# Per-half pipelining of the last block's hidden layer and projection, with a reordered kernel tail

A Trainium2 kernel in raw Bass, reviewed for correctness before it was run.

## The reference

~~~python
import numpy as np
import jax
import jax.numpy as jnp
def _softmax(x, axis=-1):
    return jax.nn.softmax(x, axis=axis)
def _gelu(x):
    return jax.nn.gelu(x, approximate=True)
def _silu(x):
    return jax.nn.silu(x)
def _sigmoid(x):
    return jax.nn.sigmoid(x)
def _layernorm(x, axis=-1, eps=1e-05):
    m = jnp.mean(x, axis=axis, keepdims=True)
    v = jnp.var(x, axis=axis, keepdims=True)
    return (x - m) / jnp.sqrt(v + eps)
def _scatter_add(tgt, idx, src, axis=0):
    return tgt.at[idx].add(src)
def _segment_sum(src, seg, n):
    return jax.ops.segment_sum(src, seg, n)
kernel_name = 'mk_gnn_preln_d1_gnn_r8_25a263'
def setup_inputs(seed: int=0):
    np.random.seed(seed)
    _w = jnp.asarray
    def _rec_inputs():
        import jax
        import jax.numpy as jnp
        _gk = jax.random.key(seed)
        x = -0.0001006 + 1 * jax.random.normal(jax.random.fold_in(_gk, 1), (6250, 96), jnp.float32)
        _s = jax.random.randint(jax.random.fold_in(_gk, 2), (100000,), 0, 6250, jnp.int32)
        _d = jax.random.randint(jax.random.fold_in(_gk, 3), (100000,), 0, 6250, jnp.int32)
        _loop = jnp.arange(6250, dtype=jnp.int32)
        src = jnp.concatenate([_s, _d, _loop])
        dst = jnp.concatenate([_d, _s, _loop])
        _o = jnp.argsort(dst, stable=True)
        src = src[_o]
        dst = dst[_o]
        edge_attr_96 = -4.21973e-05 + 0.999841 * jax.random.normal(jax.random.fold_in(_gk, 12), (206250, 96), jnp.float32)
        return (x, src, dst, edge_attr_96)
    x, src, dst, edge_attr_96 = _rec_inputs()
    def _L0_gnn_setup():
        import jax, jax.numpy as jnp
        import numpy as np
        N_NODES = 6250
        N_EDGES = 100000
        EMB = 96
        HID = 2 * EMB
        key = jax.random.key(seed)
        ks = jax.random.split(key, 8)
        h = jax.random.normal(ks[0], (N_NODES, EMB), dtype=jnp.float32)
        edge_attr = jax.random.normal(ks[1], (N_EDGES, EMB), dtype=jnp.float32)
        src = jax.random.randint(ks[2], (N_EDGES,), 0, N_NODES, dtype=jnp.int32)
        dst = jax.random.randint(ks[3], (N_EDGES,), 0, N_NODES, dtype=jnp.int32)
        W1 = jax.random.normal(ks[4], (EMB, HID), dtype=jnp.float32) * (1.0 / np.sqrt(EMB))
        b1 = jnp.zeros((HID,), dtype=jnp.float32)
        W2 = jax.random.normal(ks[5], (HID, EMB), dtype=jnp.float32) * (1.0 / np.sqrt(HID))
        b2 = jnp.zeros((EMB,), dtype=jnp.float32)
        eps = jnp.zeros((1,), dtype=jnp.float32)
        return {'h': h, 'edge_attr': edge_attr, 'src': src, 'dst': dst, 'W1': W1, 'b1': b1, 'W2': W2, 'b2': b2, 'eps': eps}
    _L0_gnn_all = _L0_gnn_setup()
    _L0_gnn_in = {k: v for k, v in _L0_gnn_all.items() if k in ('W1', 'b1', 'W2', 'b2', 'eps')}
    del _L0_gnn_all
    return {'x': x, 'src': src, 'dst': dst, 'edge_attr_96': edge_attr_96, 'L0_gnn_W1': _L0_gnn_in['W1'], 'L0_gnn_b1': _L0_gnn_in['b1'], 'L0_gnn_W2': _L0_gnn_in['W2'], 'L0_gnn_b2': _L0_gnn_in['b2'], 'L0_gnn_eps': _L0_gnn_in['eps']}
def reference(x, src, dst, edge_attr_96, L0_gnn_W1, L0_gnn_b1, L0_gnn_W2, L0_gnn_b2, L0_gnn_eps):
    import jax
    import jax.numpy as jnp
    def _L0_gnn_ref(h, edge_attr, src, dst, W1, b1, W2, b2, eps):
        import jax, jax.numpy as jnp
        import numpy as np
        N_NODES = 6250
        N_EDGES = 100000
        EMB = 96
        HID = 2 * EMB
        m = h[src] + edge_attr
        aggr = jax.ops.segment_sum(m, dst, num_segments=N_NODES)
        hidden = jax.nn.relu(aggr @ W1 + b1)
        mlp_out = hidden @ W2 + b2
        out = (1.0 + eps[0]) * h + mlp_out
        return out
    h = jnp.maximum(_layernorm(x, axis=-1), 0.0)
    x = x + _L0_gnn_ref(h, edge_attr_96, src, dst, L0_gnn_W1, L0_gnn_b1, L0_gnn_W2, L0_gnn_b2, L0_gnn_eps)
    return x
_drawn_inputs = setup_inputs
def setup_inputs(seed=0):
    import zlib
    import numpy as np
    out = dict(_drawn_inputs(seed))
    spreads = {'L0_gnn_b1': (0.0, 0.8), 'L0_gnn_b2': (0.0, 0.8)}
    factors = {}
    for name, (base, spread) in spreads.items():
        noise = np.random.default_rng([zlib.crc32(name.encode()), seed]).standard_normal(out[name].shape)
        drawn = base * np.exp(spread * noise) if base else spread * noise
        out[name] = jnp.asarray(drawn.astype(out[name].dtype))
    for name, factor in factors.items():
        out[name] = (out[name] * factor).astype(out[name].dtype)
    return out
~~~

## The kernel before

This version passed the check below.

Parts that the change does not touch are left out, as marked.

~~~python
from contextlib import ExitStack
import concourse.bass as bass
from concourse import mybir
F32 = mybir.dt.float32
I32 = mybir.dt.int32
F16 = mybir.dt.float16
ALU = mybir.AluOpType
ACT = mybir.ActivationFunctionType
AX_X = mybir.AxisListType.X
P = 128
STEP = 32
TILE_NODES = 2
TPB = P // TILE_NODES
CHUNK = 16
CHUNKS = TPB // CHUNK
OCT = 8
OCTS = TPB // OCT
GROUP = 32
GROUPS = P // GROUP
GT = 9
SPLIT = 100
TURN = 3
OBS = 4
WINS = 3
WINDOW = P // STEP
SPREAD = 64
SCALE = 4096.0
EDGES_AFTER = 2
RELU_AFTER = 4
SLOTS_AFTER = (10, 2, 0, 6, 10, 8, 4, 9)
SLOTS_FIRST = 0
GATHERED = 4
ATTACHED = (14, 24, 34, 42)
TAIL_CUTS = (8, 18, 34)
FETCH_EVERY = 23
FETCH_PER = 3
ROWS_FROM = 4
ROWS_EVERY = 13
ROWS_PER = 3
STORE_LAG = 7
KEYS_AFTER = 24
DEVIATION_AT = (15, 24)
RES_FIRST = 36
RES_ROWS = 6
def build(nc, x, src, dst, edge, w1, b1, w2, b2, eps, out):
    N, C = x.shape
    E = src.shape[0]
    H = w1.shape[1] // C
    NT = -(-N // P)
    NM = NT - GATHERED
    NLAST = N - (NT - 1) * P
    ZW = NT * TILE_NODES
    SAMPLES = -(-E // STEP)
    PAIRS = -(-NT // 2)
    MPAIRS = -(-NM // 2)
    GE = P * GT
    ELAST = E - GE
    GCOLS = PAIRS * 2 * GROUPS
    SPLITS = GCOLS // SPLIT
    FULL = E // STEP
    assert SPLITS * SPLIT == GCOLS and SPLIT <= P
    SLOT_CUTS = [sum(SLOTS_AFTER[:o]) for o in range(OCTS + 1)]
    assert SLOT_CUTS[OCTS] == NT
    assert ZW % 2 == 0 and NT <= SPREAD and len(ATTACHED) == GATHERED and not any(a % 2 for a in ATTACHED) and ATTACHED[-1] <= NM - 3
    DP = 126
    CLEAR = 96
    DW = 1632
    DK = DW // STEP
    DREST = E - DP * DW
    assert 0 < DREST < DW and DW % STEP == 0 and P * DK >= SAMPLES + WINDOW
    LASTROW = SAMPLES
    MAXR = -(-SAMPLES // 4) + 1
    HALF = 24
    FAR = 32767
    OUT_AT = P
    GATHERED_OUT_AT = 2 * P
    TURN_AT = 2 * P
    with ExitStack() as ctx:
        def sb(name, shape, dt=F32):
            return ctx.enter_context(nc.sbuf_tensor(name, shape, dt))
        def pb(name, shape, dt=F32):
            return ctx.enter_context(nc.psum_tensor(name, shape, dt))
        def sem(name):
            return ctx.enter_context(nc.semaphore(name))
        keys_dram = nc.dram_tensor("packed_keys", [P * DK, STEP * 2], I32).ap()
        h_dram = nc.dram_tensor("h_rows", [NT * P, C], F32).ap()
        x_sb = sb("x_sb", [P, NT, C])
        hl = sb("hl", [P, NT, 2 * C], F16)
        adj_home = sb("adj", [P, 2, NT, P], F16)
        adj = [adj_home[:, k, :, :] for k in range(2)]
        edge_home = sb("edges", [P, TURN, GROUPS, GT, C])
        edges = [edge_home[:, k, :, :, :] for k in range(TURN)]
        dst_sb = [sb(f"dst{k}", [P, GROUPS, GT], I32) for k in range(TURN)]
        gather_home = sb("gathered_edges", [P, 2, GROUPS, GT, C])
        gathered = [gather_home[:, k, :, :, :] for k in range(2)]
        gather_dst = [sb(f"gather_dst{k}", [P, GROUPS, GT], I32) for k in range(2)]
# ... lines 97 to 113 left out
        D = scratch[0][:, 0:DW + 1]
        S = scratch[1][:, 0:DW]
# ... lines 116 to 120 left out
        CONSTS_AT = 6 * NT + 2 * GCOLS
# ... lines 122 to 128 left out
        SH = PAIRS + 1
# ... lines 130 to 177 left out
        gbase = sb("gbase", [P, GCOLS])
        w1_sb = sb("w1_sb", [C, H, C])
        w2_sb = sb("w2_sb", [C + 1, H, C])
        b1_sb = sb("b1_sb", [C, H])
        eps_sb = sb("eps_sb", [P, 1])
        agg = sb("agg", [P, C])
        aggT = sb("aggT", [C, P])
        hid = sb("hid", [C + 1, H, P])
        ob = [sb(f"ob{k}", [P, C]) for k in range(OBS)]
        gather_agg = sb("gather_agg", [P, C])
# ... lines 188 to 193 left out
        agg_ps = [pb(f"agg_ps{k}", [P, 512]) for k in range(2)]
        mlp_ps = pb("mlp_ps", [P, 512])
        key_ps = pb("key_ps", [P, 512])
        x_clear = sem("x_clear")
        d_clear = sem("d_clear")
        s_clear = sem("s_clear")
        d_in = sem("d_in")
        s_in = sem("s_in")
        x_in = [sem(f"x_in{k}") for k in range(2)]
        w_in = sem("w_in")
        split_ready = sem("split_ready")
        words_ready = sem("words_ready")
        lows_ready = sem("lows_ready")
        keys_stored = sem("keys_stored")
        iotas = sem("iotas")
        consts = sem("consts")
        bases_ready = sem("bases_ready")
        link_done = sem("vector_chain")
        sample_hot = sem("sample_hot")
        hist_done = sem("hist_done")
        hist_ready = sem("hist_ready")
        total_done = sem("total_done")
        total_ready = sem("total_ready")
        falls_ready = sem("falls_ready")
        falls_done = sem("falls_done")
        keep_ready = sem("keep_ready")
        cnt_done = sem("cnt_done")
        row_ready = sem("row_ready")
        picked_ready = sem("picked_ready")
        spread_done = sem("spread_done")
        tab_ready = sem("tab_ready")
        group_rows_done = sem("group_rows_done")
        group_rows_ready = sem("group_rows_ready")
        group_ids_in = [sem(f"group_ids_in{k}") for k in range(SPLITS)]
        group_start_ready = sem("group_start_ready")
        starts_turned = sem("starts_turned")
        need_ready = sem("need_ready")
        spread_read = sem("spread_read")
        steps_ready = sem("steps_ready")
        var_ready = sem("var_ready")
        std_ready = sem("std_ready")
        norm_ready = sem("norm_ready")
        h_ready = sem("h_ready")
        h_stored = sem("h_stored")
        high_ready = sem("high_ready")
        hl_ready = sem("hl_ready")
        eps_ready = sem("eps_ready")
        res_ready = sem("res_ready")
        falls_clear = sem("falls_clear")
        win_in = [sem(f"win_in{k}") for k in range(WINS)]
        keys_ready = sem("keys_ready")
        turned = sem("turned")
        key_read = sem("key_read")
        z_ready = sem("z_ready")
        oct_done = sem("oct_done")
        oct_read = sem("oct_read")
        edges_in = [sem(f"edges_in{k}") for k in range(TURN)]
        ids_in = [sem(f"ids_in{k}") for k in range(TURN)]
        rel_ready = sem("rel_ready")
        hot_ready = sem("hot_ready")
        narrow_ready = sem("narrow_ready")
        edges_done = sem("edges_done")
        agg_done = sem("agg_done")
        sums_ready = sem("sums_ready")
        aggT_done = sem("aggT_done")
        aggT_ready = sem("aggT_ready")
        hid_done = sem("hid_done")
        hid_ready = sem("hid_ready")
        out_done = sem("out_done")
        out_ready = sem("out_ready")
        out_stored = [sem(f"out_stored{k}") for k in range(OBS)]
        gather_in = [sem(f"gather_in{k}") for k in range(2)]
        gather_ids_in = [sem(f"gather_ids_in{k}") for k in range(2)]
        gather_done = [sem(f"gather_done{k}") for k in range(2)]
        gather_rel = sem("gather_rel")
        gather_hot = sem("gather_hot")
        gather_summed = sem("gather_summed")
        gather_agg_read = sem("gather_agg_read")
        gather_aggT_done = sem("gather_aggT_done")
        gather_aggT_ready = sem("gather_aggT_ready")
        gather_hid_done = sem("gather_hid_done")
        gather_hid_ready = sem("gather_hid_ready")
        gather_out_done = sem("gather_out_done")
        gather_out_ready = sem("gather_out_ready")
        gather_stored = sem("gather_stored")
        g_start = sem("g_start")
        g_row = sem("g_row_chain")
        g_win_in = [sem(f"g_win_in{q}") for q in range(PAIRS)]
        g_keys = sem("g_keys_ready")
        g_turned = sem("g_turned")
        g_key_read = sem("g_key_read")
        g_ids_in = sem("g_ids_in")
        g_edges_in = sem("g_edges_in")
        g_rel = sem("g_rel_chain")
        g_hot = sem("g_hot_ready")
        g_edges_done = sem("g_edges_done")
        g_z = sem("g_z_ready")
        g_oct_done = sem("g_oct_done")
        g_oct_read = sem("g_oct_read")
        g_slots_done = sem("g_slots_done")
        g_sums = sem("g_sums_ready")
        g_aggT_done = sem("g_aggT_done")
        g_aggT = sem("g_aggT_ready")
        g_hid_done = sem("g_hid_done")
        g_hid = sem("g_hid_ready")
        g_out_done = sem("g_out_done")
        g_out_ready = sem("g_out_ready")
        g_stored = sem("g_out_stored")
        ROWS = [slice(0, HALF), slice(HALF, NT)]
        THIRDS = [slice(0, 16), slice(16, 32), slice(32, NT)]
        RES = [(RES_FIRST, NT)] + [(t, t + RES_ROWS) for t in range(0, RES_FIRST, RES_ROWS)]
        def all_stored(engine):
            for k in range(OBS):
                engine.wait_ge(out_stored[k], 16 * len(range(k, NM, OBS)))
            engine.wait_ge(gather_stored, 16 * GATHERED)
        def edges_after(b):
            return EDGES_AFTER if b else 1
        def attached(b):
            return ATTACHED.index(b) if b in ATTACHED else None
        def gathered_buffer(j):
            return (j + 1) % 2
        def edge_rows(b):
            return edges[b % TURN]
        block = ctx.enter_context(nc.Block())
        @block.sync
        def _(sp):
            sp.dma_start(D[0:CLEAR, :], bass.AP(dst.tensor, 0, [[DW, CLEAR], [1, DW + 1]])).then_inc(d_in, 16)
            sp.wait_ge(d_clear, 1)
            sp.dma_start(D[CLEAR:DP, :], bass.AP(dst.tensor, CLEAR * DW, [[DW, DP - CLEAR], [1, DW + 1]])).then_inc(d_in, 16)
            sp.dma_start(D[DP:DP + 1, 0:DREST], dst[DP * DW:E].rearrange("(o k) -> o k", o=1)).then_inc(d_in, 16)
            sp.dma_start(S[0:CLEAR, :], src[0:CLEAR * DW].rearrange("(p k) -> p k", k=DW)).then_inc(s_in, 16)
# ... lines 325 to 333 left out
            sp.dma_start(keys_dram.rearrange("(p k) e -> p (k e)", p=P), packed.rearrange("p e two -> p (e two)")).then_inc(keys_stored, 16)
            with nc.allow_non_contiguous_dma(reason="bias of 192 values to columns"):
                sp.dma_start(b1_sb[:, :], b1.rearrange("(j c) -> c j", c=C)).then_inc(w_in, 16)
            sp.dma_start(w1_sb[:, :, :], w1.rearrange("k (j c) -> k j c", c=C)).then_inc(w_in, 16)
            sp.dma_start(w2_sb[0:C, :, :], w2.rearrange("(j k) c -> k j c", k=C)).then_inc(w_in, 16)
            sp.dma_start(w2_sb[C:C + 1, 0, :], b2.rearrange("(o c) -> o c", o=1)).then_inc(w_in, 16)
            sp.dma_start(eps_sb[:, :], eps.partition_broadcast(P)).then_inc(w_in, 16)
            def load(b):
# ... lines 342 to 430 left out
        def _(pool):
# ... lines 432 to 496 left out
            ROW_OPS = 2
# ... lines 498 to 519 left out
        def _(v):
# ... lines 521 to 529 left out
            v.wait_ge(iotas, 8)
            nc.vector.memset(hid[C:C + 1, 0, :], 1.0)
            nc.vector.memset(gather_hid[C:C + 1, 0, :], 1.0)
            nc.vector.tensor_copy(iota_w[:, :], iota_i[:, 0:GROUP])
# ... lines 534 to 546 left out
            def moments(t0, t1):
                for t in range(t0, t1):
                    last = nc.vector.bn_stats(bn[:, t, :], x_sb[:, t, :])
                return last
            def variance(k):
                sl = THIRDS[k]
# ... lines 553 to 582 left out
            v.wait_ge(hist_done, 1)
            nc.vector.tensor_copy(hist[:, :], key_ps[:, 0:PAIRS]).then_inc(hist_ready, 1)
            nc.vector.scalar_tensor_tensor(packed[:, :, 0], D[:, 0:DW], float(SPREAD), packed[:, :, 0], ALU.mult, ALU.add).then_inc(words_ready, 1)
            v.wait_ge(total_done, 1)
            nc.vector.tensor_copy(total, key_ps[0:PAIRS, P:2 * P]).then_inc(total_ready, 1)
            v.wait_ge(x_in[0], 16)
            chain(moments(0, 16))
            variance(0)
            v.wait_ge(cnt_done, 1)
            chain(nc.vector.tensor_copy(cnt[:, :, :], mlp_ps[:, 0:2 * PAIRS].rearrange("p (a q) -> p a q", a=2)))
            chain(nc.vector.tensor_scalar(row[:, :], cnt[:, 0, :], 1.0, 0.0, ALU.subtract, ALU.max))
            nc.vector.tensor_copy(row_i[:, :], row[:, :]).then_inc(row_ready, 1)
# ... lines 595 to 608 left out
            v.wait_ge(spread_done, 1)
            nc.vector.tensor_copy(reach_row[:, :], key_ps[0:1, 2 * P:3 * P]).then_inc(spread_read, 1)
            chain(moments(26, 32))
            variance(1)
# ... lines 613 to 670 left out
            def keep_sorted():
                v.wait_ge(falls_done, 1)
                nc.vector.tensor_scalar(keep[:, :], mlp_ps[:, 2 * PAIRS:2 * PAIRS + 1], 0.0, None, ALU.is_equal).then_inc(keep_ready, 1)
            def relative(ids, at, buf, done, value):
                nc.vector.tensor_tensor(rel[buf][:, :, :], ids[:, :, :],
# ... lines 676 to 703 left out
            def finish(b):
                v.wait_ge(out_done, b + 1)
                if b < RES_FIRST:
                    v.wait_ge(res_ready, 2 + b // RES_ROWS)
                if b >= OBS:
                    v.wait_ge(out_stored[b % OBS], 16 * (b // OBS))
                nc.vector.tensor_tensor(ob[b % OBS][:, :], x_sb[:, b, :], mlp_ps[:, OUT_AT:OUT_AT + C], ALU.add).then_inc(out_ready, 1)
            def gathered_hots(j):
                k = gathered_buffer(j)
# ... lines 713 to 718 left out
            def next_join(n):
                v.wait_ge(agg_done, n + 1)
                if n >= 1:
                    v.wait_ge(aggT_done, n)
                join(n % 2).then_inc(sums_ready, 1)
            def finish_gathered(j):
                v.wait_ge(gather_out_done, j + 1)
                if j >= 1:
                    v.wait_ge(gather_stored, 16 * j)
                nc.vector.tensor_tensor(gather_ob[:, :], x_sb[:, NM + j, :], mlp_ps[:, GATHERED_OUT_AT:GATHERED_OUT_AT + C], ALU.add).then_inc(gather_out_ready, 1)
            for b in range(NM):
                if b == 1:
# ... lines 731 to 780 left out
            REL_OPS = 4
            def general_block(b):
# ... lines 783 to 811 left out
                nc.vector.tensor_tensor(ob[0][:, :], x_sb[:, bass.ds(b, 1), :].rearrange("p o c -> p (o c)"),
                                        mlp_ps[:, OUT_AT:OUT_AT + C], ALU.add).then_inc(g_out_ready, 1)
            with v.If(passes > 1):
                all_stored(v)
# ... lines 816 to 818 left out
        def _(act):
            def copy_keys(out, first, tiles):
                return nc.scalar.activation(
                    out[:, :, 0:tiles, :],
                    key_ps[:, 0:2 * P].rearrange("p (a t o) -> p a t o", a=2, o=1)[:, :, first:first + tiles, :].broadcast_to([P, 2, tiles, 2]),
                    ACT.Copy)
            def next_keys(q):
# ... lines 826 to 836 left out
            def take_turned(to, at):
                return nc.scalar.activation(to[:, :], key_ps[0:C, at:at + P], ACT.Copy)
            def relu(to, at):
                for j in range(H):
                    last = nc.scalar.activation(to[0:C, j, :], key_ps[0:C, at + P * j:at + P * (j + 1)], ACT.Relu, bias=b1_sb[:, j:j + 1])
                return last
            act.wait_ge(split_ready, 1)
            nc.scalar.activation(packed_lo, S_lo.rearrange("p (e o) -> p e o", o=1).broadcast_to([P, DW, 2]), ACT.Copy).then_inc(lows_ready, 1)
# ... lines 845 to 851 left out
            act.wait_ge(falls_clear, 1)
            act.wait_ge(steps_ready, 1)
            nc.scalar.activation(steps.bitcast(F32), steps, ACT.Relu, scale=-1.0, accum_out=falls[:, 0:1]).then_inc(falls_ready, 1)
            for t in range(NT):
                if t in DEVIATION_AT:
                    deviation(DEVIATION_AT.index(t) + 1)
                for k in range(3):
                    if t == THIRDS[k].start:
                        act.wait_ge(norm_ready, k + 1)
                last = nc.scalar.activation(h_sb[:, t, :], x_sb[:, t, :], ACT.Relu, bias=shift[:, t:t + 1], scale=rstd[:, t:t + 1])
                if t + 1 == HALF:
                    last.then_inc(h_ready, 1)
                if t + 1 == KEYS_AFTER:
                    next_keys(0)
                if t + 1 == HALF:
                    high_part(0)
            last.then_inc(h_ready, 1)
            high_part(1)
            act.wait_ge(w_in, 16 * 5)
            def next_turned(n):
                act.wait_ge(aggT_done, n + 1)
                take_turned(aggT, TURN_AT).then_inc(aggT_ready, 1)
            def next_relu(n):
                act.wait_ge(hid_done, n + 1)
                if n >= 1:
                    act.wait_ge(out_done, n)
                relu(hid, TURN_AT).then_inc(hid_ready, 1)
            def next_hots(b):
                act.wait_ge(narrow_ready, b)
                if b >= 2:
                    act.wait_ge(edges_done, b - 1)
                if attached(b - 1) is not None:
                    act.wait_ge(gather_summed, attached(b - 1) + 1)
                nc.scalar.activation(hot[b % 2][:, :, :], hot16[:, :, :], ACT.Copy).then_inc(hot_ready, 1)
            for b in range(NM):
                here, behind = attached(b), attached(b - 1)
                for o in range(OCTS):
                    act.wait_ge(oct_done, b * OCTS + (o + 1))
                    read_octet(b % 2, o).then_inc(oct_read, 1)
                    if o == edges_after(b):
                        if b >= 2:
                            act.wait_ge(aggT_done, b - 1)
                        if b % 2 == 0 and b // 2 + 1 < MPAIRS:
                            next_keys(b // 2 + 1)
                        if behind is not None:
                            act.wait_ge(gather_aggT_done, behind + 1)
                            take_turned(gather_aggT, 0).then_inc(gather_aggT_ready, 1)
                        if b >= 2:
                            next_turned(b - 2)
                        if 1 <= b < NM - 1:
                            next_hots(b + 1)
                    if o == RELU_AFTER:
                        if b >= 2:
                            next_relu(b - 2)
                        if behind is not None:
                            act.wait_ge(gather_hid_done, behind + 1)
                            relu(gather_hid, 0).then_inc(gather_hid_ready, 1)
                        if here is not None:
                            act.wait_ge(gather_summed, here + 1)
                            take_gathered_sums(b % 2).then_inc(gather_agg_read, 1)
                if b == 0:
                    next_hots(1)
            for n in range(NM - 2, NM):
                next_turned(n)
                next_relu(n)
            act.wait_ge(need_ready, 1)
            passes = act.value_load(need_i[0:1, 3:4], min_val=1, max_val=MAXR)
            total_passes = act.alloc_register("scalar_passes")
            act.reg_mov(total_passes, 0)
            def general_block(b, half):
                with act.Fori(0, passes):
                    n = act.snap(total_passes, min_val=0, max_val=NT * MAXR)
                    act.wait_ge(g_turned, n + 1)
                    act.wait_ge(g_z, n * CHUNKS)
                    copy_keys(key2[0], TPB * half, TPB).then_inc(g_key_read, 1)
                    act.wait_ge(g_slots_done, n)
                    for o in range(OCTS):
                        act.wait_ge(g_oct_done, n * OCTS + (o + 1))
                        read_octet(0, o).then_inc(g_oct_read, 1)
                    act.reg_add(total_passes, total_passes, 1)
                act.wait_ge(g_aggT_done, b + 1)
                take_turned(aggT, TURN_AT).then_inc(g_aggT, 1)
                act.wait_ge(g_hid_done, b + 1)
                relu(hid, TURN_AT).then_inc(g_hid, 1)
            with act.If(passes > 1):
                all_stored(act)
                with act.Fori(0, PAIRS - 1) as q:
                    general_block(q * 2, 0)
                    general_block(q * 2 + 1, 1)
                general_block(NT - 1, 0)
        @block.tensor
        def _(pe):
            pe.wait_ge(consts, 1)
            pe.wait_ge(sample_hot, 1)
            for k in range(DK):
                last = nc.tensor.matmul(key_ps[:, 0:PAIRS], slo[:, k, :], shi[:, k, 0:PAIRS], start=(k == 0), stop=(k == DK - 1))
            last.then_inc(hist_done, 1)
            pe.wait_ge(hist_ready, 1)
            nc.tensor.matmul(key_ps[0:PAIRS, P:2 * P], hist[:, :], ones[:, :], start=True, stop=True).then_inc(total_done, 1)
            pe.wait_ge(total_ready, 1)
            for a, tri in ((0, below), (1, upto)):
                nc.tensor.matmul(mlp_ps[:, PAIRS * a:PAIRS * (a + 1)], tri, hist[:, :], start=True, stop=False)
                last = nc.tensor.matmul(mlp_ps[:, PAIRS * a:PAIRS * (a + 1)], total, below[0:PAIRS, 0:PAIRS], start=False, stop=True)
            last.then_inc(cnt_done, 1)
            pe.wait_ge(picked_ready, 1)
            for k in range(SPLITS):
                last = nc.tensor.matmul(agg_ps[0][0:SPLIT, k:k + 1], picked[:, 0, :, :].rearrange("p q k -> p (q k)")[:, SPLIT * k:SPLIT * (k + 1)], ones[:, 0:1],
                                        start=True, stop=True)
            last.then_inc(group_rows_done, 1)
            pe.wait_ge(picked_ready, 3)
            for a in range(2):
                nc.tensor.matmul(oct_ps[:, 0, 512 * a:512 * a + GCOLS], ones[:, :], picked[:, a, :, :].rearrange("p q k -> p (q k)"), start=True, stop=True)
            nc.tensor.transpose(key_ps[0:1, 2 * P:3 * P], reach1[:, :], ident[:, :]).then_inc(spread_done, 1)
            def turn_keys(k, w):
                nc.tensor.matmul(key_ps[:, 0:P], keyT[k][:, :], ident16[:, :], start=True, stop=True)
                return nc.tensor.matmul(key_ps[:, P:2 * P], win_lo[w], ident16[:, :], start=True, stop=True)
            def octet(o):
                for t in range(OCT):
                    at = OCT * (o % 2) + t
                    last = nc.tensor.matmul(oct_ps[:, o % 2, P * t:P * t + ZW], lo_hot[o // 2][:, at, :], z[o // 2][:, at, :], start=True, stop=True)
                return last
            def sum_edges(rows, hots, sums, fresh):
                for t in range(GT):
                    for g in range(GROUPS):
                        last = nc.tensor.matmul(sums[GROUP * g:GROUP * (g + 1), :], hots[:, g * GT + t, :], rows[:, g, t, :],
                                                start=fresh and t == 0, stop=False, skip_group_check=True)
                return last
            def sum_slots(buf, h0, h1):
                for h in range(h0, h1):
                    last = nc.tensor.matmul(agg_ps[buf][:, 0:2 * C], adj[buf][:, h, :], hl[:, h, :], start=False, stop=(h == NT - 1),
                                            skip_group_check=True)
                return last
            def turn_sums():
                return nc.tensor.transpose(key_ps[0:C, TURN_AT:TURN_AT + P], agg[:, :], ident[:, :])
            def turn_gathered():
                return nc.tensor.transpose(key_ps[0:C, 0:P], gather_agg[:, :], ident[:, :])
            def hidden(turned_sums, at):
                for j in range(H):
                    last = nc.tensor.matmul(key_ps[0:C, at + P * j:at + P * (j + 1)], w1_sb[:, j, :], turned_sums[:, :], start=True, stop=True)
                return last
            def project(hidden_values, at):
                for j in range(H):
                    last = nc.tensor.matmul(mlp_ps[:, at:at + C], hidden_values[0:C + 1 - j, j, :], w2_sb[0:C + 1 - j, j, :], start=(j == 0), stop=(j == H - 1))
                return last
            def next_keys(q):
                pe.wait_ge(keys_ready, q + 1)
# ... lines 998 to 1000 left out
            def turn_starts(k):
                pe.wait_ge(group_start_ready, k + 1)
                nc.tensor.transpose(agg_ps[1][0:1, SPLIT * k:SPLIT * (k + 1)], group_start[:, k:k + 1], ident[0:SPLIT, 0:SPLIT]).then_inc(starts_turned, 1)
            turn_starts(0)
            pe.wait_ge(spread_read, 1)
# ... lines 1006 to 1010 left out
            def next_turn(n):
# ... lines 1012 to 1014 left out
                turn_sums().then_inc(aggT_done, 1)
            def next_hidden(n):
                pe.wait_ge(aggT_ready, n + 1)
                hidden(aggT, TURN_AT).then_inc(hid_done, 1)
            def output_free(n):
                if n >= 1:
                    pe.wait_ge(out_ready, n)
                else:
                    pe.wait_ge(keep_ready, 1)
            def next_project(n):
                pe.wait_ge(hid_ready, n + 1)
                output_free(n)
                if attached(n) is not None:
                    pe.wait_ge(gather_out_ready, attached(n) + 1)
                project(hid, OUT_AT).then_inc(out_done, 1)
            pe.wait_ge(spread_read, 2 + SPLITS)
            for b in range(NM):
                here, behind = attached(b), attached(b - 1)
                for o in range(OCTS):
                    if o % 2 == 0:
                        pe.wait_ge(z_ready, b * CHUNKS + (o // 2 + 1))
                    if b >= 1 or o >= 2:
                        pe.wait_ge(oct_read, b * OCTS + (o - 1))
                    octet(o).then_inc(oct_done, 1)
                    if o == edges_after(b):
                        if b >= 3:
                            pe.wait_ge(hid_ready, b - 2)
                        if attached(b - 2) is not None:
                            pe.wait_ge(gather_hid_ready, attached(b - 2) + 1)
                        if b % 2 == 0 and b // 2 + 1 < MPAIRS:
                            next_keys(b // 2 + 1)
                        if behind is not None:
                            pe.wait_ge(gather_agg_read, behind + 1)
                            turn_gathered().then_inc(gather_aggT_done, 1)
                        if b >= 2:
                            next_turn(b - 2)
                        if here is not None:
                            k = gathered_buffer(here)
                            pe.wait_ge(gather_hot, here + 2)
                            pe.wait_ge(gather_done[k], (here // 2 + 1) * (16 * GROUPS * GT))
                            if here >= 1:
                                pe.wait_ge(gather_agg_read, here)
                            sum_edges(gathered[k], hot[1], agg_ps[b % 2][:, 2 * C:3 * C], True).then_inc(gather_summed, 1)
                        if b == 0:
                            pe.wait_ge(gather_hot, 1)
                        else:
                            pe.wait_ge(hot_ready, b)
                        pe.wait_ge(edges_in[b % TURN], (b // TURN + 1) * (16 * GROUPS))
                        sum_edges(edge_rows(b), hot[b % 2], agg_ps[b % 2][:, 0:C], here is None).then_inc(edges_done, 1)
                        if b % 2 == 0 and b // 2 + 1 < MPAIRS:
                            pe.wait_ge(key_read, b // 2 + 2)
                        if behind is not None:
                            pe.wait_ge(aggT_ready, b - 1)
                            pe.wait_ge(gather_aggT_ready, behind + 1)
                            hidden(gather_aggT, 0).then_inc(gather_hid_done, 1)
                        if b >= 2:
                            next_hidden(b - 2)
                        if attached(b - 2) is not None:
                            output_free(b - 3)
                            project(gather_hid, GATHERED_OUT_AT).then_inc(gather_out_done, 1)
                        if b >= 3:
                            next_project(b - 3)
                    if b >= 1 and SLOTS_AFTER[o]:
                        if o == SLOTS_FIRST:
                            pe.wait_ge(oct_read, b * OCTS)
                            if behind is not None:
                                pe.wait_ge(gather_agg_read, behind + 1)
                        if b == 1 and SLOT_CUTS[o] < HALF:
                            pe.wait_ge(hl_ready, 1 if SLOT_CUTS[o + 1] <= HALF else 2)
                        elif b == 1:
                            pe.wait_ge(hl_ready, 2)
                        last = sum_slots((b - 1) % 2, SLOT_CUTS[o], SLOT_CUTS[o + 1])
                        if SLOT_CUTS[o + 1] == NT:
                            last.then_inc(agg_done, 1)
                if b == 0:
                    pe.wait_ge(falls_ready, 1)
                    nc.tensor.matmul(mlp_ps[:, 2 * PAIRS:2 * PAIRS + 1], ones[0:DP + 1, :], falls[:, :], start=True, stop=True).then_inc(falls_done, 1)
            pe.wait_ge(oct_read, NM * OCTS)
            sum_slots((NM - 1) % 2, 0, TAIL_CUTS[0])
            next_turn(NM - 2)
            sum_slots((NM - 1) % 2, TAIL_CUTS[0], TAIL_CUTS[1])
            next_hidden(NM - 2)
            next_project(NM - 3)
            sum_slots((NM - 1) % 2, TAIL_CUTS[1], TAIL_CUTS[2])
            next_project(NM - 2)
            sum_slots((NM - 1) % 2, TAIL_CUTS[2], NT).then_inc(agg_done, 1)
            next_turn(NM - 1)
            next_hidden(NM - 1)
            next_project(NM - 1)
            pe.wait_ge(need_ready, 1)
            pe.wait_ge(g_start, 1)
            passes = pe.value_load(need_i[0:1, 3:4], min_val=1, max_val=MAXR)
            total_passes = pe.alloc_register("tensor_passes")
            pe.reg_mov(total_passes, 0)
            def general_block(b):
                pe.wait_ge(g_sums, b)
                nc.tensor.matmul(agg_ps[0][:, 0:2 * C], zeros[:, :], hl[:, 0, :], start=True, stop=False, skip_group_check=True)
                with pe.Fori(0, passes):
                    n = pe.snap(total_passes, min_val=0, max_val=NT * MAXR)
                    pe.wait_ge(g_keys, n + 1)
                    pe.wait_ge(g_key_read, n)
                    turn_keys(0, 0).then_inc(g_turned, 1)
                    pe.wait_ge(g_edges_in, (n + 1) * (16 * GROUPS))
                    pe.wait_ge(g_hot, n + 1)
                    sum_edges(edges[0], hot[0], agg_ps[0][:, 0:C], False).then_inc(g_edges_done, 1)
                    for o in range(OCTS):
                        if o % 2 == 0:
                            pe.wait_ge(g_z, n * CHUNKS + (o // 2 + 1))
                        pe.wait_ge(g_oct_read, n * OCTS + o)
                        octet(o).then_inc(g_oct_done, 1)
                    pe.wait_ge(g_oct_read, (n + 1) * OCTS)
                    sum_slots(0, 0, NT).then_inc(g_slots_done, 1)
                    pe.reg_add(total_passes, total_passes, 1)
                pe.wait_ge(g_sums, b + 1)
                turn_sums().then_inc(g_aggT_done, 1)
                pe.wait_ge(g_aggT, b + 1)
                hidden(aggT, TURN_AT).then_inc(g_hid_done, 1)
                pe.wait_ge(g_hid, b + 1)
                project(hid, OUT_AT).then_inc(g_out_done, 1)
            with pe.If(passes > 1):
                all_stored(pe)
                with pe.Fori(0, NT) as b:
                    general_block(b)
_INS = ["x", "src", "dst", "edge_attr_96", "L0_gnn_W1", "L0_gnn_b1", "L0_gnn_W2", "L0_gnn_b2", "L0_gnn_eps"]
def kernel(**inputs):
    import numpy as np
    import concourse.bacc as bacc
    from concourse.bass_utils import run_bass_kernel_spmd
    nc = bacc.Bacc("TRN2", target_bir_lowering=False, num_devices=1)
    arrays, args = {}, []
    for name in _INS:
        a = np.ascontiguousarray(inputs[name])
        arrays[f"in_{name}"] = a
        args.append(nc.dram_tensor(f"in_{name}", a.shape, mybir.dt.from_np(a.dtype), kind="ExternalInput").ap())
    out = nc.dram_tensor("out", inputs["x"].shape, F32, kind="ExternalOutput").ap()
    build(nc, *args, out)
    r = run_bass_kernel_spmd(nc, [arrays], core_ids=[0])
    return r.results[0]["out"]
~~~

## The change

The tail after the last main block is a serial chain: transpose, two hidden matmuls, two ReLUs, two projection matmuls. The change splits the chain by half of the hidden width, so that ScalarE applies ReLU to the first 96 hidden units as soon as their matmul ends and TensorE projects that half while the second is still in ReLU. Two new semaphores, `last_hid_done` and `last_hid_ready`, carry the per-half handshake. The remaining slot sums are issued in one run before the projection of block NM-2, so that the last aggregation is signalled earlier.

~~~diff
--- before.py
+++ after.py
@@ -30,9 +30,9 @@
 SLOTS_AFTER = (10, 2, 0, 6, 10, 8, 4, 9)
 SLOTS_FIRST = 0
 GATHERED = 4
 ATTACHED = (14, 24, 34, 42)
-TAIL_CUTS = (8, 18, 34)
+TAIL_CUTS = (8, 18)
 FETCH_EVERY = 23
 FETCH_PER = 3
 ROWS_FROM = 4
 ROWS_EVERY = 13
@@ -258,8 +258,10 @@
         aggT_done = sem("aggT_done")
         aggT_ready = sem("aggT_ready")
         hid_done = sem("hid_done")
         hid_ready = sem("hid_ready")
+        last_hid_done = sem("last_hid_done")
+        last_hid_ready = sem("last_hid_ready")
         out_done = sem("out_done")
         out_ready = sem("out_ready")
         out_stored = [sem(f"out_stored{k}") for k in range(OBS)]
         gather_in = [sem(f"gather_in{k}") for k in range(2)]
@@ -910,11 +912,15 @@
                             act.wait_ge(gather_summed, here + 1)
                             take_gathered_sums(b % 2).then_inc(gather_agg_read, 1)
                 if b == 0:
                     next_hots(1)
-            for n in range(NM - 2, NM):
-                next_turned(n)
-                next_relu(n)
+            next_turned(NM - 2)
+            next_relu(NM - 2)
+            next_turned(NM - 1)
+            act.wait_ge(out_done, NM - 1)
+            for j in range(H):
+                act.wait_ge(last_hid_done, j + 1)
+                nc.scalar.activation(hid[0:C, j, :], key_ps[0:C, TURN_AT + P * j:TURN_AT + P * (j + 1)], ACT.Relu, bias=b1_sb[:, j:j + 1]).then_inc(last_hid_ready, 1)
             act.wait_ge(need_ready, 1)
             passes = act.value_load(need_i[0:1, 3:4], min_val=1, max_val=MAXR)
             total_passes = act.alloc_register("scalar_passes")
             act.reg_mov(total_passes, 0)
@@ -1094,14 +1100,19 @@
             next_turn(NM - 2)
             sum_slots((NM - 1) % 2, TAIL_CUTS[0], TAIL_CUTS[1])
             next_hidden(NM - 2)
             next_project(NM - 3)
-            sum_slots((NM - 1) % 2, TAIL_CUTS[1], TAIL_CUTS[2])
+            sum_slots((NM - 1) % 2, TAIL_CUTS[1], NT).then_inc(agg_done, 1)
             next_project(NM - 2)
-            sum_slots((NM - 1) % 2, TAIL_CUTS[2], NT).then_inc(agg_done, 1)
             next_turn(NM - 1)
-            next_hidden(NM - 1)
-            next_project(NM - 1)
+            pe.wait_ge(aggT_ready, NM)
+            for j in range(H):
+                nc.tensor.matmul(key_ps[0:C, TURN_AT + P * j:TURN_AT + P * (j + 1)], w1_sb[:, j, :], aggT[:, :], start=True, stop=True).then_inc(last_hid_done, 1)
+            output_free(NM - 1)
+            for j in range(H):
+                pe.wait_ge(last_hid_ready, j + 1)
+                last = nc.tensor.matmul(mlp_ps[:, OUT_AT:OUT_AT + C], hid[0:C + 1 - j, j, :], w2_sb[0:C + 1 - j, j, :], start=(j == 0), stop=(j == H - 1))
+            last.then_inc(out_done, 1)
             pe.wait_ge(need_ready, 1)
             pe.wait_ge(g_start, 1)
             passes = pe.value_load(need_i[0:1, 3:4], min_val=1, max_val=MAXR)
             total_passes = pe.alloc_register("tensor_passes")
~~~

## The check

The check is the build for the chip, then a run in the instruction-level simulator with its race detector on. The run must end, and the outputs must be finite and agree with the reference within bounds. The ways it can end:

A. it passes
B. a data race: two accesses to the same memory (SBUF, PSUM or DRAM) that nothing orders, a PSUM bank conflict among them
C. a semaphore race: a wait that different increments can meet, or an increment or clear that is not ordered with a wait and can change what the wait sees
D. deadlock or hang: instructions wait on each other for ever, whether the build finds the cycle, the simulator stops, or the run times out
E. NaN or inf turns up in an output or on the way
F. wrong values: finite, but they differ from the reference by more than the check allows
G. a read of memory that was never written or still holds another tile's data, or an access out of bounds
H. the build refuses the kernel: no space, an operand or instruction that the hardware rules do not allow, or a check of the builder such as low-precision accumulation
I. the chip stops the program with an error

## The review, before the run

The sizes are N=6250, so NT=49, NM=45, C=96, H=2 and TURN_AT=256.

**Hidden halves in `key_ps` (highest risk).** `key_ps` is `[P, 512]` fp32, which is 2 KiB per partition, so it is exactly one PSUM bank.
- The new loop writes `key_ps[0:96, 256:384]` for j=0 and `key_ps[0:96, 384:512]` for j=1. Each matmul carries its own `.then_inc(last_hid_done, 1)`, and PE waits on nothing between them.
- ScalarE runs `act.wait_ge(last_hid_done, 1)` and then reads `key_ps[0:96, 256:384]`. That wait orders the read after matmul 0 only.
- Matmul 1 writes the same bank on the same quadrants (partitions 0–95). Nothing orders it against that read.
- The columns are disjoint, so no byte is shared. The Trainium skill's PSUM page says that collisions go by bank and 32-partition quadrant, and that disjoint columns still collide.
- Overlap in time is likely. Matmul 1 is queued directly behind matmul 0, while the read starts one semaphore hop after matmul 0 ends.

**How the old code treated this bank.** The old `hidden()` incremented `hid_done` only on its last matmul, so both writes were finished before `relu` read. Other waits in the loop make sense only as bank ordering:
- PE waits on `key_read` (a read of columns 0:256) before `hidden` writes columns 256:512.
- ScalarE waits on `aggT_done` before it reads the keys.
- `output_free(0)` waits on `keep_ready`, although that read touches column 50 of `mlp_ps` and the projection writes 128:224.

The new handshake drops this rule for `key_ps`.

**Second half.** ScalarE's read for j=1 waits on `last_hid_done >= 2`, and PE writes no more of `key_ps` in the main path after that. The j=0 projection writes `mlp_ps`, a different bank, while ScalarE reads `key_ps`. This is safe.

**`hid` in SBUF.** `act.wait_ge(out_done, NM - 1)` waits for the projection of block 43, the last reader of the old `hid`. PE then reads `hid[0:97, 0, :]` after `last_hid_ready >= 1`, while ScalarE writes `hid[0:96, 1, :]`. The slices are disjoint, and the row of ones at partition 96 is not rewritten.

**`aggT` and the transpose.** `next_project(NM - 2)` waits on `hid_ready >= 44` before `next_turn(NM - 1)` overwrites columns 256:384, so the ReLU of block 43 is done. `pe.wait_ge(aggT_ready, NM)` orders the ScalarE copy before matmul 0 reuses those columns.

**`mlp_ps`.** `output_free(NM - 1)` waits on `out_ready >= 44`, so VectorE has read block 43. `start=(j == 0)` and `stop=(j == H - 1)` keep one accumulation group, and no other matmul falls between its two halves. `out_done` still receives one increment and reaches 45 for `finish(44)`.

**Semaphore counts.** `last_hid_done` and `last_hid_ready` each get two increments, from one engine in order, and are waited on at 1 and 2. `hid_done` and `hid_ready` now end at 44, and no visible wait asks for 45. About 145 semaphores are declared, against the 256 on the core, of which some are reserved.

**Reordered slot sums.** Cuts 0, 8, 18 and 49 cover every slot once. `agg_done` still rises once, on the last matmul. Block 43's projection needs `out_ready >= 43` and `hid_ready >= 44`, and neither depends on the final join, so no cycle appears. The slot sums write `agg_ps[0]`, while the join of block 43 reads `agg_ps[1]`.

**Numerics and shapes.** The operands, the bias columns `b1_sb[:, j:j + 1]` and the accumulation order match the old helpers. No uninitialised read is introduced.

The place that deserves the least trust is the unguarded second hidden matmul beside the first ReLU read. It escapes only if the detector compares bytes instead of banks. A repair is to put the second half in another free bank, or to hold the first read until both matmuls end.

A 0.16, B 0.77, C 0.01, D 0.02, E 0.005, F 0.01, G 0.005, H 0.01, I 0.01

Forecast: B

## The result

The version failed with a data race.

~~~text
PsumBankConflict: PSUM bank conflict (core 0): Activation READ(key_ps) and the earlier PE WRITE(key_ps) both use PSUM bank 7, partitions 0-31, and nothing orders them: the earlier instruction is PE instruction #7202 and engine Activation is only synchronized with PE instructions through #7201. Two engines may not access one 2048-byte PSUM bank within the same 32-partition quadrant at the same time, reads included and whether or not their bytes overlap (here partitions 0-95 on PE and 0-95 on Activation): the bank is one single-ported RAM per partition and the hardware does not arbitrate. On trn2 the NEFF runs to completion and NRT reports TRAINIUM_NC_ERROR_TYPE_PSUM_COLLISION (NRT_EXEC_COMPLETED_WITH_ERR, code 1004), a colliding read can return corrupted data and a colliding Activation or DVE write is mostly dropped; measured for every pairing of a PE write, an Activation read or write and a DVE read or write in one block, clean across quadrants and across banks. Order the two with a semaphore wait, or put them on different banks. (neuron-cc's scheduler fences such pairs, in a pass concourse does not run; Tile serializes the accesses to each PSUM bank.)
Prior Instruction I-18310 :  PE Matmult out=[dt.float32@key_ps_set+384:[[512, 96], [1, 128]]] in=[dt.float32@aggT_set:[[128, 96], [1, 128]], dt.float32@w1_sb_set+96:[[192, 96], [1, 96]]] start_tensor_calc=True stop_tensor_calc=True tile_size=(128, 128) tile_position=(0, 0)  update:S[last_hid_done]++1
Current Instruction I-9837 : ACT Activation wait:S[last_hid_done]>=1 out=[dt.float32@hid_set:[[256, 96], [1, 128]]] in=[dt.float32@key_ps_set+256:[[512, 96], [1, 128]], dt.float32@b1_sb_set:[[2, 96], [1, 1]], 1, 0] func=ActivationFunctionType.Relu  update:S[last_hid_ready]++1
~~~

## The repair

A later version passed the same check. Against the failing version:

~~~diff
--- before.py
+++ after.py
@@ -308,18 +308,20 @@
             for k in range(OBS):
                 engine.wait_ge(out_stored[k], 16 * len(range(k, NM, OBS)))
             engine.wait_ge(gather_stored, 16 * GATHERED)
         def edges_after(b):
             return EDGES_AFTER if b else 1
         def attached(b):
             return ATTACHED.index(b) if b in ATTACHED else None
         def gathered_buffer(j):
             return (j + 1) % 2
+        def last_hidden(j):
+            return key_ps[0:C, TURN_AT:TURN_AT + P] if j == 0 else oct_ps[0:C, 0, 0:P]
         def edge_rows(b):
             return edges[b % TURN]
         block = ctx.enter_context(nc.Block())
         @block.sync
         def _(sp):
             sp.dma_start(D[0:CLEAR, :], bass.AP(dst.tensor, 0, [[DW, CLEAR], [1, DW + 1]])).then_inc(d_in, 16)
             sp.wait_ge(d_clear, 1)
             sp.dma_start(D[CLEAR:DP, :], bass.AP(dst.tensor, CLEAR * DW, [[DW, DP - CLEAR], [1, DW + 1]])).then_inc(d_in, 16)
             sp.dma_start(D[DP:DP + 1, 0:DREST], dst[DP * DW:E].rearrange("(o k) -> o k", o=1)).then_inc(d_in, 16)
@@ -913,19 +915,19 @@
                             take_gathered_sums(b % 2).then_inc(gather_agg_read, 1)
                 if b == 0:
                     next_hots(1)
             next_turned(NM - 2)
             next_relu(NM - 2)
             next_turned(NM - 1)
             act.wait_ge(out_done, NM - 1)
             for j in range(H):
                 act.wait_ge(last_hid_done, j + 1)
-                nc.scalar.activation(hid[0:C, j, :], key_ps[0:C, TURN_AT + P * j:TURN_AT + P * (j + 1)], ACT.Relu, bias=b1_sb[:, j:j + 1]).then_inc(last_hid_ready, 1)
+                nc.scalar.activation(hid[0:C, j, :], last_hidden(j), ACT.Relu, bias=b1_sb[:, j:j + 1]).then_inc(last_hid_ready, 1)
             act.wait_ge(need_ready, 1)
             passes = act.value_load(need_i[0:1, 3:4], min_val=1, max_val=MAXR)
             total_passes = act.alloc_register("scalar_passes")
             act.reg_mov(total_passes, 0)
             def general_block(b, half):
                 with act.Fori(0, passes):
                     n = act.snap(total_passes, min_val=0, max_val=NT * MAXR)
                     act.wait_ge(g_turned, n + 1)
                     act.wait_ge(g_z, n * CHUNKS)
@@ -1100,19 +1102,19 @@
             next_turn(NM - 2)
             sum_slots((NM - 1) % 2, TAIL_CUTS[0], TAIL_CUTS[1])
             next_hidden(NM - 2)
             next_project(NM - 3)
             sum_slots((NM - 1) % 2, TAIL_CUTS[1], NT).then_inc(agg_done, 1)
             next_project(NM - 2)
             next_turn(NM - 1)
             pe.wait_ge(aggT_ready, NM)
             for j in range(H):
-                nc.tensor.matmul(key_ps[0:C, TURN_AT + P * j:TURN_AT + P * (j + 1)], w1_sb[:, j, :], aggT[:, :], start=True, stop=True).then_inc(last_hid_done, 1)
+                nc.tensor.matmul(last_hidden(j), w1_sb[:, j, :], aggT[:, :], start=True, stop=True).then_inc(last_hid_done, 1)
             output_free(NM - 1)
             for j in range(H):
                 pe.wait_ge(last_hid_ready, j + 1)
                 last = nc.tensor.matmul(mlp_ps[:, OUT_AT:OUT_AT + C], hid[0:C + 1 - j, j, :], w2_sb[0:C + 1 - j, j, :], start=(j == 0), stop=(j == H - 1))
             last.then_inc(out_done, 1)
             pe.wait_ge(need_ready, 1)
             pe.wait_ge(g_start, 1)
             passes = pe.value_load(need_i[0:1, 3:4], min_val=1, max_val=MAXR)
             total_passes = pe.alloc_register("tensor_passes")
~~~

## Which parts matter

Each of these was run through the same check:

- only the part of the repair at lines 317 to 317 (from `def edge_rows(b):`) of the failing version: failed with a data race, as before
- the repair without its part at lines 922 to 922 (from `nc.scalar.activation(hid[0:C, j, :], key_ps[0:C, TURN_AT + P * j:TURN_`) of the failing version: gave wrong values ("output 0 (6250, 96): relative error 6.775e-02 (under 2e-2 is asked for); farthest at (5642, 61): -31.948280334472656 for -53.938758850097656")
- the repair without its part at lines 1109 to 1109 (from `nc.tensor.matmul(key_ps[0:C, TURN_AT + P * j:TURN_AT + P * (j + 1)], w`) of the failing version: failed with a data race, as before

## Why

The fault lies between two loops that the change added. On PE, each hidden matmul carries its own increment: `nc.tensor.matmul(key_ps[0:C, TURN_AT + P * j:TURN_AT + P * (j + 1)], w1_sb[:, j, :], aggT[:, :], start=True, stop=True).then_inc(last_hid_done, 1)`. On ScalarE, `act.wait_ge(last_hid_done, j + 1)` stands in front of each ReLU.

With `TURN_AT = 2 * P` = 256, the j=0 matmul writes columns 256:384 of `key_ps` and the j=1 matmul writes 384:512. PE waits on nothing between the two. The first increment releases the j=0 ReLU, which reads columns 256:384, while the j=1 matmul may still be writing.

The columns are disjoint, but `key_ps` is `[P, 512]` in fp32. That is 2048 bytes per partition, exactly one PSUM bank. Both accesses cover partitions 0-95, so they share three 32-partition quadrants of that bank.

The message matches this. The prior instruction writes `key_ps_set+384` from `w1_sb_set+96`, which are the j=1 slices (256 + 128, and C = 96). The current one reads `key_ps_set+256` with `wait:S[last_hid_done]>=1`, the j=0 read. PE instruction #7202 is the j=1 matmul, and ScalarE is ordered only through #7201.

The version before was safe because `hidden()` returned its last matmul, so `hid_done` rose only once both halves had been written. Splitting the handshake by half left the two halves in one bank.

The repair adds `last_hidden(j)`. It keeps j=0 in `key_ps` and puts j=1 in `oct_ps[0:C, 0, 0:P]`, and both the PE loop and the ScalarE loop use it. `oct_ps` is a separate PSUM tensor, whose layout is left out above. Its uses span two rows of 8 × 128 fp32 columns, so it takes banks of its own. The j=1 matmul can then run beside the j=0 read without touching its bank.

The new place is free at that time. Earlier in the tail PE executes `pe.wait_ge(oct_read, NM * OCTS)`, that is 360, so ScalarE has read every octet of the main loop. Later PE writes to `oct_ps`, in the general passes, come after `pe.wait_ge(last_hid_ready, j + 1)` for j=1. This is a cure: the conflicting accesses now use different banks, and the semaphores are unchanged.

The partial runs show which lines work:
- The helper alone changes no instruction, and the race stays.
- Without the PE line, both halves are still written to `key_ps`, and the race stays.
- Without the ScalarE line, the race is no longer reported, but the values are wrong. ScalarE then reads `key_ps` columns 384:512, which still hold block 43's second half from `next_hidden(NM - 2)`. The transpose of block 44 overwrites only 256:384. The farthest error is at row 5642, inside block 44 (rows 5632 to 5759).

The PE line therefore removes the conflict, and the ScalarE line is needed for correct values.

The new `TAIL_CUTS`, the merged slot sums, the earlier `agg_done` and the split projection have nothing to do with the fault. All of them remain in the passing version.

Letting the j=0 ReLU wait for `last_hid_done` at 2 should also order the pair, at the cost of the overlap (not run). The evidence does not show how long the two accesses would really overlap.

## On a chip

It could do harm on a chip. The Trainium skill's PSUM page reports that a TensorE write and a ScalarE read on one bank and quadrant raise the collision error even at disjoint columns, and that the colliding read mostly returns wrong data. Whether the j=1 matmul and the j=0 ReLU overlap in time in this kernel was not measured, but nothing in the code prevents it.

## The review in hindsight

The review was right, and named the same pair of instructions that the tool reported. The deciding step was to size the tensor ("it is exactly one PSUM bank"), see that the wait at 1 "orders the read after matmul 0 only", and refuse to accept disjoint columns as enough. It also checked what the old code did: `hidden()` incremented only on its last matmul. It read the waits on `key_read`, `aggT_done` and `keep_ready` as bank ordering, since the columns touched right after each wait would not need it (the `key_read` wait also stands before later writes of the key columns).

Its first suggested repair, "put the second half in another free bank", is the one that later passed. It left open whether the detector compares bytes or banks; the message states that it compares bank and quadrant. No real flaw shows in the rest: the parts it cleared (slot cuts, `out_done` count, `hid`, `aggT`, `mlp_ps`) remain in the version that passed.

## What to carry to other kernels

When a semaphore that rose once after several matmuls is split to rise after each, check whether the later matmuls write the same PSUM bank and quadrants that the released reader touches. Disjoint columns do not separate two engines; a bank of 2 KiB per partition has to be ordered as a whole within each quadrant. If the overlap is wanted, give each piece its own bank, check that the new bank's earlier accesses are done, that no accumulation group is still open there and that its later users are ordered too, and move the writer and the reader together: moving only the writer here removed the race and left a stale read that showed up as wrong values.
